# A change to a kernel

A Trainium2 kernel in raw Bass. Each change is traced through the code before it is run; then its result is given, and at the end why.

## The inputs

The reference program's inputs, by name, type and shape:

~~~text
L0_attn_x: float32 [16, 512, 256]
L0_attn_wq: float32 [256, 256]
L0_attn_bq: float32 [256]
L0_attn_wk: float32 [256, 256]
L0_attn_bk: float32 [256]
L0_attn_wv: float32 [256, 256]
L0_attn_bv: float32 [256]
L0_attn_wbeta: float32 [256, 16]
L0_attn_bbeta: float32 [16]
L0_attn_wo: float32 [256, 256]
L0_attn_bo: float32 [256]
L0_attn_w1: float32 [256, 1024]
L0_attn_b1: float32 [1024]
L0_attn_w2: float32 [1024, 256]
L0_attn_b2: float32 [256]
L0_attn_ln1_scale: float32 [256]
L0_attn_ln2_scale: float32 [256]
L0_ffn_weight: float32 [256, 256]
L0_ffn_disha: float32 [64, 256]
~~~

## The kernel

This version passes the check below. Parts that the changes do not touch are left out, as marked.

~~~python
from contextlib import ExitStack
import concourse.bass as bass
from concourse import mybir
F32 = mybir.dt.float32
F16 = mybir.dt.float16
ALU = mybir.AluOpType
ACT = mybir.ActivationFunctionType
P = 128
B, S, D, H, FF = 16, 512, 256, 16, 1024
E = D // H
C = 32
CHUNKS = S // C
G4 = 4
BG = B // G4
KT = D // P
MT = FF // P
Q4 = 4
HH = 2
UN = BG * KT * HH
LN = B * KT * HH
SEL = P // LN
Q2 = Q4 // SEL
RH = G4 // 2
HN = RH * P
EPS_LN, EPS_RMS, EPS_K = 1e-5, 1e-6, 1e-6
# ... lines 26 to 43 left out
    def bank(self, name):
        return self.banks[self.at[name][1]]
    def count(self, name, which, p):
        ph, b, before, _, _ = self.at[name]
        total = before[which]
        for other, times in self.done(ph, p):
            total = total + times * self.per[other][b][which]
        return total
    def on_free(self, name, p):
        _, b, _, last, _ = self.at[name]
        which = 1 if last[-1] == "A" else 2
        return self.sems[which][b], self.count(name, which, p)
    def on_filled(self, name, p):
        return self.sems[0][self.at[name][1]], self.count(name, 0, p) + 1
    def on_act(self, name, p):
        return self.sems[1][self.at[name][1]], self.count(name, 1, p) + 1
    def on_dve(self, name, p):
        return self.sems[2][self.at[name][1]], self.count(name, 2, p) + 1
    def filled(self, name):
        return self.sems[0][self.at[name][1]]
    def act_read(self, name):
        return self.sems[1][self.at[name][1]]
    def dve_read(self, name):
        return self.sems[2][self.at[name][1]]
class Steps:
    def __init__(self):
        self.n = 0
    def one(self):
        self.n += 1
        return 1
def gated_delta_block(nc, A):
    x, out = A["L0_attn_x"], A["out"]
    ctx = ExitStack()
    with ctx:
        def sb(name, shape, dt=F32):
            return ctx.enter_context(nc.sbuf_tensor(name, shape, dt))
        def sem(name):
            return ctx.enter_context(nc.semaphore(name))
# ... lines 82 to 121 left out
        regI = sb("regI", [P, 4 * part])
# ... lines 123 to 136 left out
        def head_blocks(name):
            flat = sb(name, [P, HH * (bw + E)], F16)
            blocks = flat[:, 0:HH * bw].rearrange("p (h z u n) -> p h z u n", h=HH, z=2, n=P)
            diag = flat[:, :].rearrange("p (h w) -> p h w", h=HH)[:, :, 0:bw].rearrange("p h (v n) -> p h v n", n=P)
            return flat, blocks, diag
# ... lines 142 to 153 left out
        ps = [ctx.enter_context(nc.psum_tensor(f"ps{i}", [P, 512], F32)) for i in range(8)]
# ... lines 155 to 157 left out
        setup_dve, setup_pe, blocks_clear = sem("setup_dve"), sem("setup_pe"), sem("blocks_clear")
        setup_low = sem("setup_low")
        x_loaded, stats_ready, sd1_ready = sem("x_loaded"), sem("stats_ready"), sem("sd1_ready")
        ms_ready, sd2_ready, hs_ready = sem("ms_ready"), sem("sd2_ready"), sem("hs_ready")
# ... lines 162 to 186 left out
        def rota(tag, banks, phases, done):
            return Rota(banks, *[[sem(f"{tag}{w}{i}") for i in range(len(banks))]
                                 for w in ("_filled", "_act_read", "_dve_read")], phases, done)
        def floor0(v):
            return max(v, 0) if type(v) is int else v
        def capped(v, top):
            return min(v, top) if type(v) is int else v
        def before_cd(ph, c):
            if ph == "D3":
                return [("D3", c), ("D1", capped(c + 1, CHUNKS)), ("T", capped(c + 2, CHUNKS)),
                        ("D2", capped(c + 1, CHUNKS))]
            if ph == "D1":
                return [("D3", c), ("D1", c), ("T", capped(c + 1, CHUNKS)), ("D2", c)]
            if ph == "T":
                return [("D3", floor0(c - 1)), ("D1", c), ("T", c), ("D2", floor0(c - 1))]
            return [("D3", c), ("D1", c + 1), ("T", capped(c + 2, CHUNKS)), ("D2", c)]
        ra = rota("a", [ps[4], ps[5]], {"A": a_fills}, lambda ph, c: [("A", c)])
        rd = rota("d", [ps[6], ps[7]], {"D3": d3_fills, "D1": d1_fills, "T": t_fills, "D2": d2_fills}, before_cd)
        def tokens(ap, c, b):
            return ap.rearrange("(r b) t d -> b t r d", b=BG)[b, bass.ds(c * C, C), :, :]
        def mm3(out_, lh, rh, first, last=True, skip=False):
            passes = ((0, 0), (0, 1), (1, 0))
            for n, (a, b) in enumerate(passes):
                ins = nc.tensor.matmul(out_, lh(a), rh(b), start=first and n == 0,
                                       stop=last and n == 2, skip_group_check=skip)
            return ins
        def turn64(out_, in_, hp):
            if hp.start == 0:
                return nc.tensor.transpose(out_[hp], in_, ident[hp, hp])
            return nc.tensor.matmul(out_[hp], in_, ident[hp, hp], start=True, stop=True)
        def sp_load_a(sp, c, first=False):
            if not first:
                sp.wait_ge(*ra.on_filled("hT1", c - 1))
            for b in range(BG):
                sp.dma_start(xa[b * C:(b + 1) * C, :, :], tokens(x, c, b)).then_inc(x_loaded, 16)
        def sp_load_d(sp, d, k):
            for b in range(BG):
                sp.dma_start(xd[b * C:(b + 1) * C, k, :, :], tokens(x, d, b)).then_inc(xd_loaded, 16)
        def sp_store(sp, d, k):
            sp.wait_ge(*rd.on_dve("ff0", d))
            sp.wait_ge(*rd.on_dve("ff1", d))
            for b in range(BG):
                sp.dma_start(tokens(out, d, b), xd[b * C:(b + 1) * C, k, :, :]).then_inc(out_stored, 16)
            sp.wait_ge(out_stored, d * (16 * BG) + 16 * BG)
            sp.sem_inc(xd_free, 1)
# ... lines 232 to 254 left out
        def pe_beta(pe, a):
            pe.wait_ge(*ra.on_free("beta", a))
            for t in range(KT):
                ins = mm3(ra.bank("beta")[:, :], lambda z: wbeta[:, z, t, :], lambda z: hf[:, z, t, :],
                          t == 0, t == KT - 1)
            ins.then_inc(ra.filled("beta"), 1)
        def pe_norms(pe, a):
            for g in range(KT):
                n = f"ks{g}"
                pe.wait_ge(*ra.on_act(f"k{g}", a))
                pe.wait_ge(*ra.on_free(n, a))
                for r in range(G4):
                    ins = nc.tensor.matmul(ra.bank(n)[:, r * 8:(r + 1) * 8], ksq[:, g, r * P:(r + 1) * P],
                                           head_col[:, :, :].rearrange("p q h -> p (q h)"), start=True, stop=True)
                ins.then_inc(ra.filled(n), 1)
        def pe_norms_back(pe, a):
            for g in range(KT):
                n = f"kr{g}"
                pe.wait_ge(rn_ready, a * KT + g + 1)
                pe.wait_ge(*ra.on_free(n, a))
                for r in range(G4):
                    ins = nc.tensor.transpose(ra.bank(n)[:, r * P:(r + 1) * P], ksq[:, g, r * P:(r + 1) * P],
                                              ident[:, :])
                ins.then_inc(ra.filled(n), 1)
        def pe_gram(pe, a, r):
            pe.wait_ge(kblk_ready, a * G4 + r + 1)
            for g in range(KT):
                n = f"G{r}{g}"
                pe.wait_ge(*ra.on_free(n, a))
                for b in range(BG):
                    u = g * BG + b
                    ins = mm3(ra.bank(n)[:, b * P:(b + 1) * P],
                              lambda z: kblk[:, z, u, :, :].rearrange("p q t -> p (q t)"),
                              lambda z: kqm[:, r % 2, z, u, :, :, :].rearrange("p h a t -> p (h a t)"), True)
                ins.then_inc(ra.filled(n), 1)
        def pe_lanes(pe, a, fills):
# ... lines 291 to 301 left out
        def pe_lanes_beta(pe, a):
            pe.wait_ge(beta_ready, a + 1)
            pe.wait_ge(*ra.on_free("LB", a))
            pe.sem_inc(pe_passed, 1)
            for s in reversed(range(SEL)):
                hp = slice(s * LN, (s + 1) * LN)
                ins = turn64(ra.bank("LB")[:, 0:R64], beta_j[hp, :], hp)
            ins.then_inc(ra.filled("LB"), 1)
# ... lines 310 to 321 left out
        def pe_ksqs(pe, c, k, r):
            pe.wait_ge(sblk_ready, c * G4 + r + 1)
            pe.wait_ge(o_ready, floor0(c * G4 + r - 1))
            for b in range(BG):
                for g in range(KT):
                    u = b * KT + g
                    t0 = (r * BG + b) * C
                    ins = mm3(xbank[r % 2][:, u * 2 * C:(u + 1) * 2 * C], lambda z: sblk[:, z, u, :],
                              lambda z: kq[:, z, k, :, g, t0:t0 + C], u == 0, u == BG * KT - 1, True)
            ins.then_inc(ksqs_done, 1)
        def pe_u(pe, c, r):
# ... lines 333 to 336 left out
            for b in range(BG):
                for g in range(KT):
                    for hh in range(HH):
                        u = (b * KT + g) * HH + hh
                        ins = mm3(ubank[:, u * E:(u + 1) * E],
                                  lambda z: tblk[:, z, u, :, :].rearrange("p q i -> p (q i)"),
                                  lambda z: rr16[:, z, r % 2, b * KT + g, hh * E:(hh + 1) * E], True)
            ins.then_inc(u_filled, 1)
        def pe_s_and_o(pe, c, k, r):
            pe.wait_ge(ublk_ready, c * G4 + r + 1)
            pe.wait_ge(p_ready, c * G4 + r + 1)
            for b in range(BG):
                for g in range(KT):
                    for hh in range(HH):
                        u = (b * KT + g) * HH + hh
                        s = ((r * BG + b) * KT + g) * E
                        ins = mm3(state[:, s:s + E], lambda z: kjb[:, hh, z, g * BG + b, :],
                                  lambda z: uc[:, r % 2, z, u * E:(u + 1) * E], False, True, True)
            ins.then_inc(ds_done, 1)
            for b in range(BG):
                for g in range(KT):
                    for hh in range(HH):
                        s = (b * KT + g) * 2 * C + C
                        ins = mm3(xbank[r % 2][:, s:s + C], lambda z: ub[:, hh, z, b * KT + g, :],
                                  lambda z: pt[:, z, k, g, r * BG + b, hh, :], False, True, True)
            ins.then_inc(o_filled, 1)
        def add_row(out_, which):
            nc.tensor.matmul(out_, ones_row[:, :], bias_rows[:, 0, which, :], start=True, stop=False)
            nc.tensor.matmul(out_, ones_row[:, :], bias_rows[:, 1, which, :], start=False, stop=False)
        def pe_out_proj(pe, d, h):
# ... lines 367 to 409 left out
        def pe_ffn(pe, d):
            for h in range(2):
# ... lines 412 to 419 left out
                ins.then_inc(rd.filled(n), 1)
        def pe_chunk(pe, c, k, t=True, a=True, d=True, o=True):
            if a:
                pe_project(pe, c + 1, "k")
# ... lines 424 to 493 left out
        def row_halves(bank):
            return bank[:, :].rearrange("p (r t n) -> p t r n", r=RH, t=KT)
        def col_halves(tile, z, h):
            return tile[:, z, :, h * HN:(h + 1) * HN].rearrange("p t (r n) -> p t r n", r=RH)
        def act_norm1(act, a):
            act.wait_ge(stats_ready, a + 1)
            nc.scalar.activation(sd1[:, :], mv[:, :, 1], ACT.Sqrt, bias=eps_ln[:, 0:1]).then_inc(sd1_ready, 1)
        def act_norm2(act, a):
            act.wait_ge(ms_ready, a + 1)
            nc.scalar.activation(sd2[:, :], ms[:, :], ACT.Sqrt).then_inc(sd2_ready, 1)
        def act_turned(act, a):
            for h in range(2):
                n = f"hT{h}"
                act.wait_ge(*ra.on_filled(n, a))
                nc.scalar.activation(col_halves(hf, 0, h), row_halves(ra.bank(n)),
                                     ACT.Copy).then_inc(ra.act_read(n), 1)
        def act_keys(act, a):
            act.wait_ge(kn_split, a)
            for g in range(KT):
                n = f"k{g}"
                bias = qkv_bias[:, 0, g:g + 1]
                act.wait_ge(*ra.on_filled(n, a))
                nc.scalar.activation(kraw[:, g, :], ra.bank(n)[:, :], ACT.Identity, bias=bias)
                nc.scalar.activation(ksq[:, g, :], ra.bank(n)[:, :], ACT.Square,
                                     bias=bias).then_inc(ra.act_read(n), 1)
        def act_queries(act, a, k):
            for g in range(KT):
                n = f"q{g}"
                act.wait_ge(*ra.on_filled(n, a))
                nc.scalar.activation(kq[:, 0, k, 1, g, :], ra.bank(n)[:, :], ACT.Identity,
                                     bias=qkv_bias[:, 1, g:g + 1]).then_inc(ra.act_read(n), 1)
        def act_norms(act, a):
            for g in range(KT):
                n = f"ks{g}"
                act.wait_ge(*ra.on_filled(n, a))
                nc.scalar.activation(sdk[:, g, :], ra.bank(n)[:, 0:G4 * 8], ACT.Sqrt).then_inc(ra.act_read(n), 1)
        def act_values(act, a, k):
            for g in range(KT):
                n = f"v{g}"
                act.wait_ge(*ra.on_filled(n, a))
                nc.scalar.activation(vf[:, k, g, :], ra.bank(n)[:, :], ACT.Identity,
                                     bias=qkv_bias[:, 2, g:g + 1]).then_inc(ra.act_read(n), 1)
        def act_beta(act, a):
            act.wait_ge(*ra.on_filled("beta", a))
            act.wait_ge(beta_ready, a)
            nc.scalar.activation(beta_f[:, :], ra.bank("beta")[:, :], ACT.Identity, bias=beta_bias[:, 0:1],
                                 scale=0.5).then_inc(ra.act_read("beta"), 1)
        def act_tanh(act, a):
            act.wait_ge(*ra.on_act("beta", a))
            nc.scalar.activation(beta_f[:, :], beta_f[:, :], ACT.Tanh).then_inc(tanh_ready, 1)
        def act_keys_high(act, a, k):
            for g in range(KT):
                act.wait_ge(*ra.on_dve(f"kr{g}", a))
                nc.scalar.activation(kq[:, 0, k, 0, g, :], kraw[:, g, :], ACT.Copy).then_inc(knhi_ready, 1)
        def act_gram(act, a, r):
            for g in range(KT):
                n = f"G{r}{g}"
                act.wait_ge(*ra.on_filled(n, a))
                src = ra.bank(n)[:, :].rearrange("p (b h s) -> p b h s", b=BG, h=HH)[:, :, :, 0:C]
                dst = gram.rearrange("p (b g h) i -> p b g h i", b=B, g=KT)
                nc.scalar.activation(dst[:, r * BG:(r + 1) * BG, g, :, :], src,
                                     ACT.Copy).then_inc(ra.act_read(n), 1)
        def act_p_high(act, a, k, r):
            act.wait_ge(*ra.on_dve(f"G{r}0", a))
            act.wait_ge(*ra.on_dve(f"G{r}1", a))
            nc.scalar.activation(p_part(0, k, r), ptmp[:, :, :, :], ACT.Copy).then_inc(phi_ready, 1)
        def p_part(z, k, r):
            return pt[:, z, k, :, r * BG:(r + 1) * BG, :, :].rearrange("p g b h i -> p g (b h) i")
        def act_lanes(act, a):
            act.wait_ge(inv_ready, a)
            for i8 in range(4):
                n = f"LA{i8}"
                act.wait_ge(*ra.on_filled(n, a))
                nc.scalar.activation(al[:, i8 * 8:i8 * 8 + 8, :, :].rearrange("p i q j -> p (i q j)"),
                                     ra.bank(n)[:, :], ACT.Copy).then_inc(ra.act_read(n), 1)
            act.wait_ge(*ra.on_filled("LB", a))
            nc.scalar.activation(bl[:, :, :].rearrange("p q j -> p (q j)"), ra.bank("LB")[:, 0:R64],
                                 ACT.Copy).then_inc(ra.act_read("LB"), 1)
        def act_state(act, c):
            act.wait_ge(ds_done, c * G4)
            nc.scalar.activation(st[:, 0, :], state[:, :], ACT.Copy).then_inc(sh_ready, 1)
        def act_t(act, c):
            for i8 in range(4):
                n = f"TF{i8}"
                act.wait_ge(*rd.on_filled(n, c))
                nc.scalar.activation(tt[:, 0, :, i8 * 8:i8 * 8 + 8].rearrange("p l i -> p i l"),
                                     rd.bank(n)[:, :].rearrange("p (i l) -> p i l", i=8),
                                     ACT.Copy).then_inc(rd.act_read(n), 1)
        def act_t_blocks(act, c, r):
            act.wait_ge(u_filled, c * G4 + r)
            if r == 0:
                act.wait_ge(*rd.on_act("TF3", c))
            for q in range(Q4):
                ins = nc.scalar.activation(tblk[:, 0, :, q, :], tt[:, 0, r * UN:(r + 1) * UN, :], ACT.Copy,
                                           scale=quad_col[:, q:q + 1])
            ins.then_inc(thi_ready, 1)
        def act_r(act, c, r):
            act.wait_ge(rj_ready, c * G4 + r + 1)
            nc.scalar.activation(rr16[:, 0, r % 2, :, :], rj[:, :, :], ACT.Copy).then_inc(rh_ready, 1)
        def act_u(act, c, r):
            act.wait_ge(u_filled, c * G4 + r + 1)
            nc.scalar.activation(uc[:, r % 2, 0, :], ubank[:, 0:UN * E], ACT.Copy).then_inc(uh_ready, 1)
        def act_o(act, c, r, d):
            act.wait_ge(o_filled, c * G4 + r + 1)
            if d:
                act.wait_ge(*rd.on_filled(f"x1{r // RH}", c - 1))
            src = xbank[r % 2][:, :].rearrange("p (b g s) -> p g b s", b=BG, g=KT)[:, :, :, C:2 * C]
            dst = of[:, 0, r, :, :].rearrange("p g (b t) -> p g b t", b=BG)
            nc.scalar.activation(dst, src, ACT.Copy).then_inc(oh_ready, 1)
        def act_layer_norm(act, d, k):
            act.wait_ge(xd_loaded, d * (16 * BG) + 16 * BG)
            for r in range(G4):
                ins = nc.scalar.activation(x1[:, r, :], xd[:, k, r, :], ACT.Identity, bias=nmr[:, k, r:r + 1],
                                           scale=rsd[:, k, r:r + 1])
            ins.then_inc(lnx_ready, 1)
        def act_squares(act, d):
            for r in range(G4):
                act.wait_ge(*rd.on_dve(f"x1{r // RH}", d))
                nc.scalar.activation(ge[:, r // 2, r % 2, :], x1[:, r, :], ACT.Square,
                                     accum_out=ssq[:, r:r + 1]).then_inc(ssq_ready, 1)
            act.wait_ge(ssq_ready, (d + 1) * G4)
            nc.scalar.activation(sdr[:, :], ssq[:, :], ACT.Sqrt, bias=eps_rms[:, 0:1],
                                 scale=1.0 / D).then_inc(sdr_ready, 1)
        def act_turned_d(act, d, tag):
            for h in range(2):
                n = f"{tag}{h}"
                act.wait_ge(*rd.on_filled(n, d))
                nc.scalar.activation(col_halves(hd, 0, h), row_halves(rd.bank(n)),
                                     ACT.Copy).then_inc(rd.act_read(n), 1)
# ... lines 623 to 637 left out
        def act_norm_y(act, d):
            act.wait_ge(y_stats, d + 1)
            nc.scalar.activation(sdy[:, :], mv2[:, :, 1], ACT.Sqrt, bias=eps_ln[:, 0:1]).then_inc(sdy_ready, 1)
        def act_chunk(act, c, k, t=True, a=True, d=True, o=True):
            act_state(act, c)
            if a:
# ... lines 644 to 713 left out
        V = nc.vector
        def dve_keep_norm(dve, n, k, d):
            if d:
                dve.wait_ge(lnx_ready, n - 1)
            V.tensor_copy(rsd[:, k, :], rstd[:, :])
            V.scalar_tensor_tensor(out=nmr[:, k, :], in0=mv[:, :, 0], scalar=-1.0, in1=rstd[:, :],
                                   op0=ALU.mult, op1=ALU.mult).then_inc(dve_step, own.one())
            dve.wait_ge(dve_step, own.n)
        def dve_norm1(dve, a):
            dve.wait_ge(x_loaded, a * (16 * BG) + 16 * BG)
            for r in range(G4):
                V.bn_stats(bn6[:, r, :], xa[:, r, :]).then_inc(dve_step, own.one())
            dve.wait_ge(dve_step, own.n)
            for r in range(G4):
                ins = V.bn_aggr(mv[:, r, :], bn6[:, r, :])
            ins.then_inc(stats_ready, 1)
        def dve_norm2(dve, a):
            dve.wait_ge(sd1_ready, a + 1)
            V.reciprocal(rstd[:, :], sd1[:, :]).then_inc(dve_step, own.one())
            dve.wait_ge(dve_step, own.n)
            V.tensor_tensor(ms[:, :], mv[:, :, 1], rstd[:, :], ALU.mult).then_inc(dve_step, own.one())
            dve.wait_ge(dve_step, own.n)
            V.tensor_tensor(ms[:, :], ms[:, :], rstd[:, :], ALU.mult).then_inc(dve_step, own.one())
            dve.wait_ge(dve_step, own.n)
            V.tensor_scalar(ms[:, :], ms[:, :], EPS_RMS, None, ALU.add).then_inc(ms_ready, 1)
        def dve_norm3(dve, a):
            dve.wait_ge(sd2_ready, a + 1)
            V.reciprocal(rr[:, :], sd2[:, :]).then_inc(dve_step, own.one())
            dve.wait_ge(dve_step, own.n)
            V.tensor_tensor(rr[:, :], rr[:, :], rstd[:, :], ALU.mult).then_inc(dve_step, own.one())
            dve.wait_ge(dve_step, own.n)
            for r in range(G4):
                V.tensor_scalar(xa[:, r, :], xa[:, r, :], mv[:, r, 0:1], rr[:, r:r + 1],
                                ALU.subtract, ALU.mult).then_inc(hs_ready, 1)
        def dve_turned(dve, a):
            for h in range(2):
                n = f"hT{h}"
                dve.wait_ge(*ra.on_act(n, a))
                V.tensor_tensor(col_halves(hf, 1, h), row_halves(ra.bank(n)), col_halves(hf, 0, h),
                                ALU.subtract).then_inc(ra.dve_read(n), 1)
        def dve_queries(dve, a, k):
            for g in range(KT):
                n = f"q{g}"
                dve.wait_ge(*ra.on_act(n, a))
                V.scalar_tensor_tensor(out=kq[:, 1, k, 1, g, :], in0=ra.bank(n)[:, :],
                                       scalar=qkv_bias[:, 1, g:g + 1], in1=kq[:, 0, k, 1, g, :],
                                       op0=ALU.add, op1=ALU.subtract).then_inc(ra.dve_read(n), 1)
# ... lines 761 to 770 left out
        def dve_beta(dve, a):
            dve.wait_ge(tanh_ready, a + 1)
            V.tensor_scalar(beta_f[:, :], beta_f[:, :], 0.5, 0.5, ALU.mult, ALU.add).then_inc(dve_step, own.one())
            dve.wait_ge(dve_step, own.n)
            V.transpose(beta_t[:, :, :].rearrange("p b t -> p (b t)"), beta_f[:, :]).then_inc(dve_step, own.one())
            dve.wait_ge(dve_step, own.n)
            V.tensor_copy(beta_j[:, :].rearrange("p (b g) -> p b g", g=KT * HH),
                          beta_t[:, :, 0:KT * HH]).then_inc(beta_ready, 1)
        def dve_keys(dve, a):
            for g in range(KT):
                n = f"kr{g}"
                dve.wait_ge(*ra.on_filled(n, a))
                V.tensor_tensor(kraw[:, g, :], kraw[:, g, :], ra.bank(n)[:, :], ALU.mult).then_inc(ra.dve_read(n), 1)
        def dve_keys_low(dve, a, k):
            dve.wait_ge(knhi_ready, a * KT + KT)
            V.tensor_tensor(kq[:, 1, k, 0, :, :], kraw[:, :, :], kq[:, 0, k, 0, :, :],
                            ALU.subtract).then_inc(kn_split, 1)
            dve.wait_ge(kn_split, a + 1)
        def dve_key_blocks(dve, a, k, r, first=False):
            if not (first and r < 2):
                dve.wait_ge(*ra.on_filled(f"G{(r - 2) % G4}1", a if r >= 2 else a - 1))
            for z in range(2):
                src = kq[:, z, k, :, :, r * P:(r + 1) * P].rearrange("p w g (b t) -> p w g b t", b=BG)
                for hh in range(HH):
                    V.tensor_scalar(kqm[:, r % 2, z, :, hh, :, :].rearrange("p (g b) w t -> p w g b t", g=KT), src,
                                    par_col[:, hh:hh + 1], None, ALU.mult)
            if not (first and r == 0):
                dve.wait_ge(*ra.on_filled(f"G{(r - 1) % G4}1", a if r else a - 1))
            src = kq[:, :, k, 0, :, r * P:(r + 1) * P].rearrange("p z g (b t) -> p z g b t", b=BG)
            for q in range(Q4):
                ins = V.tensor_scalar(kblk[:, :, :, q, :].rearrange("p z (g b) t -> p z g b t", g=KT), src,
                                      quad_col[:, q:q + 1], None, ALU.mult)
            ins.then_inc(kblk_ready, 1)
        def dve_p_mask(dve, a, r):
            dve.wait_ge(p_ready, a * G4 + r)
            for g in range(KT):
                n = f"G{r}{g}"
                dve.wait_ge(*ra.on_act(n, a))
                src = ra.bank(n)[:, :].rearrange("p (u s) -> p u s", s=2 * C)[:, :, C:2 * C]
                V.tensor_tensor(ptmp[:, g, :, :], src, causal[:, :].unsqueeze(1).to_broadcast([P, BG * HH, C]),
                                ALU.mult).then_inc(ra.dve_read(n), 1)
        def dve_p_low(dve, a, k, r):
            dve.wait_ge(phi_ready, a * G4 + r + 1)
            V.tensor_tensor(p_part(1, k, r), ptmp[:, :, :, :], p_part(0, k, r), ALU.subtract).then_inc(p_ready, 1)
        def dve_state(dve, c):
            dve.wait_ge(sh_ready, c + 1)
            V.tensor_tensor(st[:, 1, :], state[:, :], st[:, 0, :], ALU.subtract).then_inc(dve_step, own.one())
            dve.wait_ge(dve_step, own.n)
        def dve_s_blocks(dve, c, r):
            dve.wait_ge(ksqs_done, c * G4 + r)
            for z in range(2):
                src = st[:, z, r * P:(r + 1) * P].rearrange("p (u d) -> p u d", d=E)
                ins = V.tensor_tensor(sblk[:, z, :, :].rearrange("p u (h d) -> p u h d", d=E),
                                      src.unsqueeze(2).to_broadcast([P, BG * KT, 2 * Q4, E]),
                                      head_mask[:, :, :].unsqueeze(1).to_broadcast([P, BG * KT, 2 * Q4, E]),
                                      ALU.mult)
            ins.then_inc(sblk_ready, 1)
# ... lines 828 to 837 left out
        def dve_t_blocks(dve, c, r):
            dve.wait_ge(u_filled, c * G4 + r)
            for q in range(Q4):
                ins = V.tensor_scalar(tblk[:, 1, :, q, :], tt[:, 1, r * UN:(r + 1) * UN, :], quad_col[:, q:q + 1],
                                      None, ALU.mult)
            ins.then_inc(tlo_ready, 1)
        def dve_r(dve, c, k, r):
            dve.wait_ge(ksqs_done, c * G4 + r + 1)
            src = xbank[r % 2][:, :].rearrange("p (b g s) -> p b g s", b=BG, g=KT)[:, :, :, 0:C]
            val = vf[:, k, :, r * P:(r + 1) * P].rearrange("p g (b t) -> p b g t", b=BG)
            V.tensor_tensor(rf[:, :, :].rearrange("p (b g) t -> p b g t", b=BG), val, src,
                            ALU.subtract).then_inc(dve_step, own.one())
            dve.wait_ge(dve_step, own.n)
            V.transpose(rj[:, :, :].rearrange("p u t -> p (u t)"),
                        rf[:, :, :].rearrange("p u t -> p (u t)")).then_inc(rj_ready, 1)
        def dve_r_low(dve, c, r):
            dve.wait_ge(rh_ready, c * G4 + r + 1)
            V.tensor_tensor(rr16[:, 1, r % 2, :, :], rj[:, :, :], rr16[:, 0, r % 2, :, :],
                            ALU.subtract).then_inc(r_ready, 1)
# ... lines 857 to 876 left out
        def dve_o(dve, c, r):
            dve.wait_ge(oh_ready, c * G4 + r + 1)
            src = xbank[r % 2][:, :].rearrange("p (b g s) -> p g b s", b=BG, g=KT)[:, :, :, C:2 * C]
            dst = of[:, :, r, :, :].rearrange("p z g (b t) -> p z g b t", b=BG)
            V.tensor_tensor(dst[:, 1], src, dst[:, 0], ALU.subtract).then_inc(o_ready, 1)
        def dve_x1(dve, d, h):
            dve.wait_ge(lnx_ready, d + 1)
            n = f"x1{h}"
            dve.wait_ge(*rd.on_filled(n, d))
            rs = slice(h * RH, (h + 1) * RH)
            V.tensor_tensor(x1[:, rs, :], rd.bank(n)[:, :].rearrange("p (r d) -> p r d", r=RH), x1[:, rs, :],
                            ALU.add).then_inc(rd.dve_read(n), 1)
        def dve_residual(dve, d, k):
            dve.wait_ge(*rd.on_dve("x10", d))
            dve.wait_ge(*rd.on_dve("x11", d))
            V.tensor_tensor(xd[:, k, :, :], xd[:, k, :, :], x1[:, :, :], ALU.add).then_inc(dve_step, own.one())
        def dve_rms(dve, d):
            dve.wait_ge(sdr_ready, d + 1)
            V.reciprocal(rdr[:, :], sdr[:, :]).then_inc(dve_step, own.one())
            dve.wait_ge(dve_step, own.n)
            for r in range(G4):
                V.tensor_scalar(x1[:, r, :], x1[:, r, :], rdr[:, r:r + 1], None, ALU.mult).then_inc(hs1_ready, 1)
        def dve_turned_d(dve, d, tag):
            for h in range(2):
                n = f"{tag}{h}"
                dve.wait_ge(*rd.on_act(n, d))
                V.tensor_tensor(col_halves(hd, 1, h), row_halves(rd.bank(n)), col_halves(hd, 0, h),
                                ALU.subtract).then_inc(rd.dve_read(n), 1)
        def dve_gelu(dve, d, fills):
            for m2 in fills:
                dve.wait_ge(*rd.on_act(f"w11{m2}", d))
                ms2 = slice(m2 * 2, m2 * 2 + 2)
                V.tensor_tensor(gg[:, 1, ms2, :], ge[:, m2 % 2, :, :], gg[:, 0, ms2, :],
                                ALU.subtract).then_inc(gl_ready[1], 1)
        def dve_y(dve, d, k, h):
            n = f"w2{h}"
            dve.wait_ge(*rd.on_filled(n, d))
            rs = slice(h * RH, (h + 1) * RH)
            V.tensor_tensor(xd[:, k, rs, :], rd.bank(n)[:, :].rearrange("p (r d) -> p r d", r=RH), xd[:, k, rs, :],
                            ALU.add).then_inc(rd.dve_read(n), 1)
            dve.wait_ge(*rd.on_dve(n, d))
            for r in range(h * RH, (h + 1) * RH):
                V.bn_stats(bn6d[:, r, :], xd[:, k, r, :]).then_inc(dve_step, own.one())
        def dve_y_stats(dve, d):
            dve.wait_ge(dve_step, own.n)
            for r in range(G4):
                ins = V.bn_aggr(mv2[:, r, :], bn6d[:, r, :])
            ins.then_inc(y_stats, 1)
        def dve_y_norm(dve, d, k):
            dve.wait_ge(sdy_ready, d + 1)
            V.reciprocal(rdy[:, :], sdy[:, :]).then_inc(dve_step, own.one())
            dve.wait_ge(dve_step, own.n)
            for r in range(G4):
                V.tensor_scalar(x1[:, r, :], xd[:, k, r, :], mv2[:, r, 0:1], rdy[:, r:r + 1],
                                ALU.subtract, ALU.mult).then_inc(hs2_ready, 1)
        def dve_out(dve, d, k):
            for h in range(2):
                n = f"ff{h}"
                dve.wait_ge(*rd.on_filled(n, d))
                rs = slice(h * RH, (h + 1) * RH)
                V.tensor_tensor(xd[:, k, rs, :], rd.bank(n)[:, :].rearrange("p (r d) -> p r d", r=RH), xd[:, k, rs, :],
                                ALU.add).then_inc(rd.dve_read(n), 1)
        def dve_chunk(dve, c, k, t=True, a=True, d=True, o=True):
            n, l = c + 1, c - 1
            dve_state(dve, c)
# ... lines 942 to 953 left out
            if a:
                dve_keys_low(dve, n, 1 - k)
                dve_key_blocks(dve, n, 1 - k, 0)
            if d:
                dve_x1(dve, l, 0)
# ... lines 959 to 962 left out
            if a:
                dve_key_blocks(dve, n, 1 - k, 1)
                dve_p_mask(dve, n, 0)
            if d:
                dve_turned_d(dve, l, "h1")
            if not d:
                dve_p_low(dve, n, 1 - k, 0)
            if a:
                dve_key_blocks(dve, n, 1 - k, 2)
                dve_p_mask(dve, n, 1)
            if not d:
                dve_p_low(dve, n, 1 - k, 1)
            if a:
                dve_key_blocks(dve, n, 1 - k, 3)
                dve_p_mask(dve, n, 2)
                dve_keep_norm(dve, n, 1 - k, d)
                dve_beta(dve, n)
            if not d:
                dve_p_low(dve, n, 1 - k, 2)
            if a:
                dve_p_mask(dve, n, 3)
            if not d:
                dve_p_low(dve, n, 1 - k, 3)
            dve_r(dve, c, k, 0)
            dve_r_low(dve, c, 0)
            dve_s_blocks(dve, c, 1)
            dve_kj(dve, c, k, 0)
            dve_r(dve, c, k, 1)
            dve_r_low(dve, c, 1)
            dve_t(dve, c)
            dve_t_blocks(dve, c, 0)
            dve_s_blocks(dve, c, 2)
            dve_u(dve, c, 0)
            dve_t_blocks(dve, c, 1)
            dve_kj(dve, c, k, 1)
            dve_o(dve, c, 0)
            dve_u(dve, c, 1)
            dve_t_blocks(dve, c, 2)
            dve_r(dve, c, k, 2)
            dve_r_low(dve, c, 2)
            dve_s_blocks(dve, c, 3)
            if d:
                dve_y(dve, l, 1 - k, 0)
            dve_kj(dve, c, k, 2)
            dve_o(dve, c, 1)
            dve_u(dve, c, 2)
            dve_t_blocks(dve, c, 3)
            if d:
                dve_gelu(dve, l, [0, 1])
            if t:
                dve_norm1(dve, c + 2)
            dve_r(dve, c, k, 3)
            dve_r_low(dve, c, 3)
            if d:
                dve_gelu(dve, l, [2, 3])
            if t:
                dve_norm2(dve, c + 2)
            dve_kj(dve, c, k, 3)
            dve_o(dve, c, 2)
            dve_u(dve, c, 3)
            if t:
                dve_norm3(dve, c + 2)
            dve_o(dve, c, 3)
            if t:
                dve_turned(dve, c + 2)
            if d:
                dve_y(dve, l, 1 - k, 1)
                dve_y_stats(dve, l)
        def pool_p_low(pool, a, k, r):
            pool.wait_ge(phi_ready, a * G4 + r + 1)
            nc.gpsimd.tensor_tensor(p_part(1, k, r), ptmp[:, :, :, :], p_part(0, k, r),
                                    ALU.subtract).then_inc(p_ready, 1)
        def pool_gelu(pool, d, m2):
            pool.wait_ge(*rd.on_act(f"w10{m2}", d))
            ms2 = slice(m2 * 2, m2 * 2 + 2)
            nc.gpsimd.tensor_tensor(gg[:, 1, ms2, :], ge[:, m2 % 2, :, :], gg[:, 0, ms2, :],
                                    ALU.subtract).then_inc(gl_ready[0], 1)
        def pool_chunk(pool, c, k, a=True, d=True):
            for r in range(G4):
                if a and d:
                    pool_p_low(pool, c + 1, 1 - k, r)
                if d:
                    pool_gelu(pool, c - 1, r)
            if a:
                pool_inverse(pool, c + 1)
        def pool_inverse(pool, a, first=False):
            g = nc.gpsimd
            if not first:
                pool.wait_ge(*rd.on_filled("TF2", a - 1))
                pool.wait_ge(*rd.on_filled("TF3", a - 1))
            pool.wait_ge(*ra.on_act("LA3", a))
            pool.wait_ge(*ra.on_act("LA2", a))
            pool.wait_ge(*ra.on_act("LB", a))
            beta_i = bl[:, :, :].rearrange("p q i -> p i q")
            g.tensor_tensor(al[:, :, :, :], al[:, :, :, :], beta_i.unsqueeze(3).to_broadcast([P, C, Q2, C]),
                            ALU.mult).then_inc(pool_step, pown.one())
            g.memset(tl[:, :, :, :].rearrange("p i q m -> p (i q m)"), 0.0).then_inc(pool_step, pown.one())
            pool.wait_ge(pool_step, pown.n)
            tflat = tl[:, :, :, :].rearrange("p i q m -> p (i q m)")
            for q in range(Q2):
                diag = tflat[:, q * C:q * C + (C - 1) * (Q2 * C + 1) + 1:Q2 * C + 1]
                ins = g.tensor_copy(diag, bl[:, q, :])
            ins.then_inc(pool_step, pown.one())
            pool.wait_ge(pool_step, pown.n)
            for j in range(C - 1):
                rows, cols = C - 1 - j, j + 1
                tmp = prod[:, 0:rows * Q2 * cols].rearrange("p (i q m) -> p i q m", i=rows, q=Q2)
                shape = [P, rows, Q2, cols]
                g.tensor_tensor(tmp, al[:, j + 1:C, :, j:j + 1].to_broadcast(shape),
                                tl[:, j:j + 1, :, 0:cols].to_broadcast(shape), ALU.mult).then_inc(pool_step, pown.one())
                pool.wait_ge(pool_step, pown.n)
                dst = tl[:, j + 1:C, :, 0:cols]
                last = g.tensor_tensor(dst, dst, tmp, ALU.subtract)
                if j == C - 2:
                    last.then_inc(inv_ready, 1)
                else:
                    last.then_inc(pool_step, pown.one())
                    pool.wait_ge(pool_step, pown.n)
        stage_a, stage_t = regI[:, 0:2 * part], regI[:, 2 * part:4 * part]
        w1_in = stage_a[:, 0:KT * FF].rearrange("p (t n) -> p t n", t=KT)
        w2_in = stage_a[:, KT * FF:KT * FF + MT * D].rearrange("p (t n) -> p t n", t=MT)
        sq_in = stage_t[:, 0:6 * KT * D].rearrange("p (w t n) -> p w t n", w=6, t=KT)
        dish = stage_t[:, 3072:3072 + D]
        wb_in = stage_t[:, 3328:3328 + KT * H].rearrange("p (t h) -> p t h", t=KT)
        wb_pad = stage_t[:, 3584:3584 + KT * P].rearrange("p (t h) -> p t h", t=KT)
        def rows(ap):
            return ap.rearrange("(t p) n -> p t n", p=P)
        loads_a = [(sq_in[:, 0], rows(A["L0_attn_wk"])), (sq_in[:, 1], rows(A["L0_attn_wq"])),
                   (sq_in[:, 2], rows(A["L0_attn_wv"])), (wb_in, rows(A["L0_attn_wbeta"])),
                   (ln_cols[:, 0, :], A["L0_attn_ln1_scale"].rearrange("(t p) -> p t", p=P))]
        for i, w in enumerate(("bk", "bq", "bv")):
            loads_a.append((qkv_bias[:, i, :], A[f"L0_attn_{w}"].rearrange("(t p) -> p t", p=P)))
        loads_b = [(sq_in[:, 4], rows(A["L0_ffn_weight"])), (w1_in, rows(A["L0_attn_w1"])),
                   (w2_in, rows(A["L0_attn_w2"])), (sq_in[:, 3], rows(A["L0_attn_wo"])),
                   (dish[0:R64, :], A["L0_ffn_disha"]), (dish[R64:P, :], A["L0_ffn_disha"]),
                   (ln_cols[:, 1, :], A["L0_attn_ln2_scale"].rearrange("(t p) -> p t", p=P)),
                   (b1_cols[:, :], A["L0_attn_b1"].rearrange("(t p) -> p t", p=P)),
                   (bias_in[:, 0, :], A["L0_attn_bo"].rearrange("(a n) -> a n", a=1)),
                   (bias_in[:, 1, :], A["L0_attn_b2"].rearrange("(a n) -> a n", a=1))]
        bb = A["L0_attn_bbeta"].rearrange("(g q h a) -> g q h a", g=KT, q=Q4, a=1)
        late = [(beta_bias[q * C + g * HH:q * C + (g + 1) * HH, :], bb[g, q]) for g in range(KT) for q in range(Q4)]
        block = ctx.enter_context(nc.Block())
        @block.sync
        def _(sp):
            sp_load_a(sp, 0, True)
            for dst, src in loads_a:
                sp.dma_start(dst, src, allow_slow_non_contiguous=True).then_inc(wa_loaded, 16)
            sp.wait_ge(setup_pool, 1)
            for dst, src in late:
                sp.dma_start(dst, src).then_inc(wa_loaded, 16)
            for dst, src in loads_b:
                sp.dma_start(dst, src, allow_slow_non_contiguous=True).then_inc(wb_loaded, 16)
            sp_load_a(sp, 1)
            sp_load_d(sp, 0, 0)
            sp_load_d(sp, 1, 1)
            sp_load_a(sp, 2)
            sp_load_a(sp, 3)
            with sp.Fori(1, CHUNKS // 2 - 1) as p:
                for c, k in ((p * 2, 0), (p * 2 + 1, 1)):
                    sp_store(sp, c - 2, k)
                    sp_load_d(sp, c, k)
                    sp_load_a(sp, c + 2)
            for c in range(CHUNKS - 2, CHUNKS + 2):
                sp_store(sp, c - 2, c % 2)
                if c < CHUNKS:
                    sp_load_d(sp, c, c % 2)
        @block.gpsimd
        def _(pool):
            g = nc.gpsimd
            g.memset(beta_bias[:, :], 0.0).then_inc(setup_pool, 1)
            for t in (ident, quad_col, head_col, causal):
                t2 = t[:, :] if len(t.shape) == 2 else t[:, :, :]
                ins = g.memset(t2, 0.0 if t is ident else 1.0)
            for t, v in ((eps_ln, EPS_LN), (eps_rms, EPS_RMS), (ones_row, 1.0)):
                ins = g.memset(t[:, :], v)
            ins.then_inc(pool_step, pown.one())
            pool.wait_ge(pool_step, pown.n)
            g.affine_select(out=ident[:, :], in_=ident[:, :], compare_op=ALU.not_equal, fill=1.0, base=0,
                                 pattern=[[-1, P]], channel_multiplier=1).then_inc(pool_step, pown.one())
            pool.wait_ge(pool_step, pown.n)
            hc = head_col[:, :, :].rearrange("p q h -> p (q h)")
            g.affine_select(out=hc, in_=hc, compare_op=ALU.is_ge, fill=0.0, base=0,
                                 pattern=[[-E, 8]], channel_multiplier=1).then_inc(pool_step, pown.one())
            pool.wait_ge(pool_step, pown.n)
            g.affine_select(out=hc, in_=hc, compare_op=ALU.is_ge, fill=0.0, base=E - 1,
                                 pattern=[[E, 8]], channel_multiplier=-1).then_inc(pool_step, pown.one())
            pool.wait_ge(pool_step, pown.n)
            g.affine_select(out=quad_col[:, :], in_=quad_col[:, :], compare_op=ALU.is_ge, fill=0.0, base=0,
                                 pattern=[[-C, Q4]], channel_multiplier=1).then_inc(pool_step, pown.one())
            pool.wait_ge(pool_step, pown.n)
            g.affine_select(out=quad_col[:, :], in_=quad_col[:, :], compare_op=ALU.is_ge, fill=0.0,
                                 base=C - 1, pattern=[[C, Q4]], channel_multiplier=-1).then_inc(pool_step, pown.one())
            pool.wait_ge(pool_step, pown.n)
            for q in range(Q4):
                c = causal[q * C:(q + 1) * C, :]
                g.affine_select(out=c, in_=c, compare_op=ALU.is_ge, fill=0.0, base=0,
                                     pattern=[[1, C]], channel_multiplier=-1).then_inc(pool_step, pown.one())
                pool.wait_ge(pool_step, pown.n)
            g.tensor_tensor(par_col[:, :], head_col[:, 0, :], head_col[:, 1, :], ALU.add).then_inc(pool_step, pown.one())
            for q in range(2, Q4):
                pool.wait_ge(pool_step, pown.n)
                g.tensor_tensor(par_col[:, :], par_col[:, :], head_col[:, q, :],
                                ALU.add).then_inc(pool_step, pown.one())
            hb = hc.unsqueeze(2).to_broadcast([P, 8, E])
            g.tensor_copy(head_mask[:, :, :], hb)
            g.tensor_copy(quad_mask[:, :, :], quad_col[:, :].unsqueeze(2).to_broadcast([P, Q4, E])
                          ).then_inc(setup_pool, 1)
            pool.wait_ge(setup_act, 2)
            pool.wait_ge(setup_dve, 3)
            g.tensor_tensor(wo[:, 1, :, :], sq_in[:, 3], wo[:, 0, :, :], ALU.subtract)
            g.tensor_tensor(wffn[:, 1, :, :], sq_in[:, 5], wffn[:, 0, :, :], ALU.subtract)
            g.tensor_tensor(bias_rows[:, 1, :, :], bias_in[:, :, :], bias_rows[:, 0, :, :], ALU.subtract)
            pool.wait_ge(setup_act, 3)
            g.tensor_tensor(w1[:, 1, :, :], w1_in, w1[:, 0, :, :], ALU.subtract)
            pool.wait_ge(setup_act, 4)
            g.tensor_tensor(w2[:, 1, :, :], w2_in, w2[:, 0, :, :], ALU.subtract).then_inc(setup_low, 1)
            pool.wait_ge(setup_low, 1)
            pool.wait_ge(pool_step, pown.n)
            pool.sem_clear(pool_step)
            pown.n = 0
            for r in range(G4):
                pool_p_low(pool, 0, 0, r)
            pool_inverse(pool, 0, True)
            pool_chunk(pool, 0, 0, d=False)
            pool_chunk(pool, 1, 1)
            pool.wait_ge(pool_step, pown.n)
            pool.sem_clear(pool_step)
            pown.n = 0
            with pool.Fori(1, CHUNKS // 2 - 1) as p:
                pool_chunk(pool, p * 2, 0)
                pool_chunk(pool, p * 2 + 1, 1)
                pool.wait_ge(pool_step, pown.n)
                pool.sem_clear(pool_step)
                pown.n = 0
            pool_chunk(pool, CHUNKS - 2, 0)
            pool_chunk(pool, CHUNKS - 1, 1, a=False)
            for m2 in range(4):
                pool_gelu(pool, CHUNKS - 1, m2)
        @block.scalar
        def _(act):
            act_norm1(act, 0)
            act_norm2(act, 0)
            act.wait_ge(setup_dve, 1)
            for w in range(3):
                nc.scalar.activation(wqkv[:, 0, w, :, :], sq_in[:, w], ACT.Copy)
            nc.scalar.activation(wbeta[:, 0, :, :], wb_pad, ACT.Copy).then_inc(setup_act, 1)
            act_turned(act, 0)
            act_keys(act, 0)
            act_queries(act, 0, 0)
            act_norms(act, 0)
            act.wait_ge(setup_dve, 3)
            nc.scalar.activation(wo[:, 0, :, :], sq_in[:, 3], ACT.Copy)
            nc.scalar.activation(wffn[:, 0, :, :], sq_in[:, 5], ACT.Copy)
            nc.scalar.activation(bias_rows[:, 0, :, :], bias_in[:, :, :], ACT.Copy).then_inc(setup_act, 1)
            act_values(act, 0, 0)
            nc.scalar.activation(w1[:, 0, :, :], w1_in, ACT.Copy).then_inc(setup_act, 1)
            nc.scalar.activation(w2[:, 0, :, :], w2_in, ACT.Copy).then_inc(setup_act, 1)
            act_beta(act, 0)
            act_tanh(act, 0)
            act_keys_high(act, 0, 0)
            for r in range(G4):
                act_gram(act, 0, r)
                act_p_high(act, 0, 0, r)
            act_lanes(act, 0)
            act_norm1(act, 1)
            act_norm2(act, 1)
            act_turned(act, 1)
            act_chunk(act, 0, 0, d=False, o=False)
            act_chunk(act, 1, 1, o=False)
            with act.Fori(1, CHUNKS // 2 - 1) as p:
                act_chunk(act, p * 2, 0)
                act_chunk(act, p * 2 + 1, 1)
            act_chunk(act, CHUNKS - 2, 0, t=False)
            act_chunk(act, CHUNKS - 1, 1, t=False, a=False)
            last = CHUNKS - 1
            act_norm_y(act, last - 1)
            act_turned_d(act, last - 1, "h2")
            act_layer_norm(act, last, 1)
            act_squares(act, last)
            act_turned_d(act, last, "h1")
            act_gelu(act, last, 0, range(4))
            act_gelu(act, last, 1, range(4))
            act_norm_y(act, last)
            act_turned_d(act, last, "h2")
        @block.tensor
        def _(pe):
            pe.wait_ge(setup_pool, 2)
            pe.wait_ge(blocks_clear, 1)
            nc.tensor.matmul(state[:, :], kjb[:, 0, 0, 0, :], kjb[:, 0, 0, 0:4, :].rearrange("p u n -> p (u n)"),
                             start=True, stop=True)
            pe_turn(pe, 0)
            pe.wait_ge(setup_dve, 2)
            pe_project(pe, 0, "k")
            pe_project(pe, 0, "q")
            pe.wait_ge(wb_loaded, 16 * len(loads_b))
            for t in range(KT):
                for o in range(KT):
                    ins = nc.tensor.transpose(ps[6][:, (t * KT + o) * P:(t * KT + o + 1) * P],
                                              sq_in[:, 4, o, t * P:(t + 1) * P], ident[:, :])
            ins.then_inc(setup_pe, 1)
            pe_norms(pe, 0)
            pe_project(pe, 0, "v")
            pe_norms_back(pe, 0)
            pe_beta(pe, 0)
            for r in range(G4):
                pe_gram(pe, 0, r)
            pe_lanes(pe, 0, range(4))
            pe_lanes_beta(pe, 0)
            pe_turn(pe, 1)
            pe_chunk(pe, 0, 0, d=False, o=False)
            pe_chunk(pe, 1, 1, o=False)
            with pe.Fori(1, CHUNKS // 2 - 1) as p:
                pe_chunk(pe, p * 2, 0)
                pe_chunk(pe, p * 2 + 1, 1)
            pe_chunk(pe, CHUNKS - 2, 0, t=False)
            pe_chunk(pe, CHUNKS - 1, 1, t=False, a=False)
            last = CHUNKS - 1
            pe_turn_d(pe, last - 1, "h2", hs2_ready)
            pe_ffn(pe, last - 1)
            pe_out_proj(pe, last, 0)
            pe_out_proj(pe, last, 1)
            pe_turn_d(pe, last, "h1", hs1_ready)
            for h in range(2):
                pe_w1(pe, last, h, range(4))
                for r in range(RH):
                    pe_w2(pe, last, h, r, 0)
                    pe_w2(pe, last, h, r, 1)
            pe_turn_d(pe, last, "h2", hs2_ready)
            pe_ffn(pe, last)
        @block.vector
        def _(dve):
            V.memset(wb_pad.rearrange("p t h -> p (t h)"), 0.0).then_inc(dve_step, own.one())
            V.memset(kjb_flat[:, :], 0.0)
            V.memset(ub_flat[:, :], 0.0).then_inc(blocks_clear, 1)
            dve.wait_ge(blocks_clear, 1)
            dve.wait_ge(setup_pool, 2)
            dve_norm1(dve, 0)
            dve.wait_ge(wa_loaded, 16 * (len(loads_a) + len(late)))
            V.tensor_scalar(beta_bias[:, :], beta_bias[:, :], 0.5, None, ALU.mult)
            for t in range(KT):
                for w in range(3):
                    V.tensor_scalar(sq_in[:, w, t, :], sq_in[:, w, t, :], ln_cols[:, 0, t:t + 1], None, ALU.mult)
                src = wb_in[:, t, :].rearrange("p (g q h) -> p q g h", g=KT, q=Q4)
                dst = wb_pad[:, t, :].rearrange("p (q s) -> p q s", q=Q4)[:, :, 0:4].rearrange(
                    "p q (g h) -> p q g h", g=KT)
                ins = V.tensor_scalar(dst, src, ln_cols[:, 0, t:t + 1], None, ALU.mult)
            ins.then_inc(setup_dve, 1)
            dve_norm2(dve, 0)
            dve_norm3(dve, 0)
            dve_keep_norm(dve, 0, 0, False)
            dve.wait_ge(setup_act, 1)
            for w in range(3):
                V.tensor_tensor(wqkv[:, 1, w, :, :], sq_in[:, w], wqkv[:, 0, w, :, :], ALU.subtract)
            V.tensor_tensor(wbeta[:, 1, :, :], wb_pad, wbeta[:, 0, :, :], ALU.subtract).then_inc(setup_dve, 1)
            dve_turned(dve, 0)
            dve_queries(dve, 0, 0)
            dve.wait_ge(wb_loaded, 16 * len(loads_b))
            for t in range(KT):
                V.tensor_scalar(w1_in[:, t, :], w1_in[:, t, :], ln_cols[:, 1, t:t + 1], None, ALU.mult)
            dve.wait_ge(setup_pe, 1)
            for t in range(KT):
                ins = V.tensor_tensor(sq_in[:, 5, t, :], ps[6][:, t * D:(t + 1) * D], dish, ALU.add)
            ins.then_inc(setup_dve, 1)
            dve_norms(dve, 0)
            dve_keys(dve, 0)
            dve_beta(dve, 0)
            dve_keys_low(dve, 0, 0)
            for r in range(G4):
                dve_key_blocks(dve, 0, 0, r, True)
                dve_p_mask(dve, 0, r)
            dve_norm1(dve, 1)
            dve_norm2(dve, 1)
            dve_norm3(dve, 1)
            dve_turned(dve, 1)
            dve_chunk(dve, 0, 0, d=False, o=False)
            dve_chunk(dve, 1, 1, o=False)
            dve.wait_ge(dve_step, own.n)
            dve.sem_clear(dve_step)
            own.n = 0
            with dve.Fori(1, CHUNKS // 2 - 1) as p:
                dve_chunk(dve, p * 2, 0)
                dve_chunk(dve, p * 2 + 1, 1)
                dve.wait_ge(dve_step, own.n)
                dve.sem_clear(dve_step)
                own.n = 0
            dve_chunk(dve, CHUNKS - 2, 0, t=False)
            dve_chunk(dve, CHUNKS - 1, 1, t=False, a=False)
            last = CHUNKS - 1
            dve_y_norm(dve, last - 1, 0)
            dve_turned_d(dve, last - 1, "h2")
            dve_out(dve, last - 1, 0)
            dve_x1(dve, last, 0)
            dve_x1(dve, last, 1)
            dve_residual(dve, last, 1)
            dve_rms(dve, last)
            dve_turned_d(dve, last, "h1")
            dve_y(dve, last, 1, 0)
            dve_gelu(dve, last, range(4))
            dve_y(dve, last, 1, 1)
            dve_y_stats(dve, last)
            dve_y_norm(dve, last, 1)
            dve_turned_d(dve, last, "h2")
            dve_out(dve, last, 1)
_INS = ['L0_attn_x', 'L0_attn_wq', 'L0_attn_bq', 'L0_attn_wk', 'L0_attn_bk', 'L0_attn_wv', 'L0_attn_bv',
        'L0_attn_wbeta', 'L0_attn_bbeta', 'L0_attn_wo', 'L0_attn_bo', 'L0_attn_w1', 'L0_attn_b1', 'L0_attn_w2',
        'L0_attn_b2', 'L0_attn_ln1_scale', 'L0_attn_ln2_scale', 'L0_ffn_weight', 'L0_ffn_disha']
def kernel(**inputs):
    import numpy as _np
    import concourse.bacc as _bacc
    from concourse import mybir as _mybir
    from concourse.bass_utils import run_bass_kernel_spmd as _run
    nc = _bacc.Bacc("TRN2", target_bir_lowering=False, num_devices=1)
    arrays, args = {}, {}
    for name in _INS:
        a = _np.ascontiguousarray(inputs[name])
        arrays[f"in_{name}_dram"] = a
        args[name] = nc.dram_tensor(f"in_{name}_dram", a.shape, _mybir.dt.from_np(a.dtype), kind="ExternalInput").ap()
    args["out"] = nc.dram_tensor("out_0_dram", (16, 512, 256), _mybir.dt.float32, kind="ExternalOutput").ap()
    gated_delta_block(nc, args)
    r = _run(nc, [arrays], core_ids=[0])
    return r.results[0]["out_0_dram"]
~~~

## The check

Each version is built for the chip and then run in the instruction-level simulator with its race detector on. The run must end, and the outputs must be finite and agree with the reference within bounds. A version can fail by a data race, a semaphore race, a deadlock, NaN or inf, wrong values, a read of memory that it has not written, or a refusal by the build. The simulator fills memory that was never written with NaN and refuses most reads of bytes that still belong to an earlier tile. The race detector takes semaphore waits and drains, with what follows from them, as order. Queue order serves between TensorE's matmuls and transposes, except in the row-tile case below; on another engine it does not order a compute instruction's write after an earlier compute instruction's read, whatever the distance. It also counts as data races, when nothing orders them, two engines on one PSUM bank and 32-partition quadrant, reads included; two matmuls from different row tiles of one tiling mode into one bank and quadrant; and two Pool instructions in which different Q7 cores both read or both write the same 16 partitions, the cores being counted from each operand's start partition. A wait on an engine's compute instruction covers its earlier compute instructions. Most reads of SBUF or PSUM bytes last written under another tensor's name are refused, padding included.

## Change 1, to the kernel above

~~~diff
--- before.py
+++ after.py
@@ -1180,8 +1180,6 @@
             pool.wait_ge(pool_step, pown.n)
             pool.sem_clear(pool_step)
             pown.n = 0
-            for r in range(G4):
-                pool_p_low(pool, 0, 0, r)
             pool_inverse(pool, 0, True)
             pool_chunk(pool, 0, 0, d=False)
             pool_chunk(pool, 1, 1)
@@ -1221,6 +1219,8 @@
             act_tanh(act, 0)
             act_keys_high(act, 0, 0)
             for r in range(G4):
+                if r == 1:
+                    act.wait_ge(setup_low, 1)
                 act_gram(act, 0, r)
                 act_p_high(act, 0, 0, r)
             act_lanes(act, 0)
@@ -1327,9 +1327,13 @@
             dve_keys(dve, 0)
             dve_beta(dve, 0)
             dve_keys_low(dve, 0, 0)
-            for r in range(G4):
+            dve_key_blocks(dve, 0, 0, 0, True)
+            for r in range(1, G4):
                 dve_key_blocks(dve, 0, 0, r, True)
-                dve_p_mask(dve, 0, r)
+                dve_p_mask(dve, 0, r - 1)
+                dve_p_low(dve, 0, 0, r - 1)
+            dve_p_mask(dve, 0, G4 - 1)
+            dve_p_low(dve, 0, 0, G4 - 1)
             dve_norm1(dve, 1)
             dve_norm2(dve, 1)
             dve_norm3(dve, 1)
~~~

### Trace

1. Hunks.
 - Pool: the loop `pool_p_low(pool, 0, 0, r)` goes; it waited on `phi_ready`, read `ptmp` and `p_part(0,0,r)`, wrote `p_part(1,0,r)` and incremented `p_ready` four times.
 - ScalarE: at r == 1 it adds `act.wait_ge(setup_low, 1)`.
 - VectorE: `dve_key_blocks` moves one round ahead of `dve_p_mask`, and `dve_p_low(0, 0, r)` follows each mask; buffers `kqm`, `kblk`, `ptmp`, `pt`.

2. Do the `p_ready` totals still match? Chunk 0 needs four increments: `dve_p_low` gives them for r = 0..3. Chunk 1 comes from `if not d: dve_p_low(dve, n, 1 - k, r)` in `dve_chunk(0)`, reaching 8. Chunk 2 comes from `pool_chunk(pool, 1, 1)`, `if a and d`, giving 9 to 12. Pool's first increment waits for `phi_ready` 9, which needs `act_p_high(2,0)`, which needs the masks of chunk 2, whose `dve_p_mask` waited for `p_ready` 8. The counts agree, and the changeover of incrementing engines is ordered.

3. Can the new VectorE order deadlock? `key_blocks(0)`: no waits, `kblk_ready` 1. `key_blocks(1)`: the first wait is skipped, the second is G01 filled. `pe_gram(0)` needs `kblk_ready` 1, and its two fills use the two `ra` banks, with earlier readers `dve_keys` and `act_beta` already queued ahead; `dve_beta` itself waited for tanh. It fills without mask 0. `p_mask(0)` waits `p_ready` 0 and the ScalarE reads of G00, G01, for which `act_gram(0,0)` has no new wait. `p_low(0)` waits `phi_ready` 1; `act_p_high(0)` needs only masks G00, G01.

4. Middle trip, r = 2: `key_blocks(2)` waits G01 (filled) and G11. G11 needs `kblk_ready` 2, already given, and banks freed by mask 0, already done. `p_mask(1)` waits `p_ready` 1, given by `p_low(0)`, then `act_gram(0,1)`, behind the new `setup_low` wait. Last: `key_blocks(3)` needs G21, freed by mask 1; `p_mask(3)` waits `p_ready` 3; `p_low(3)` waits `phi_ready` 4 from `act_p_high(3)`. Each wait has its supplier earlier.

5. Does ScalarE's new wait close a cycle? Pool increments `setup_low` after `setup_act` 2, 3, 4 and `setup_dve` 3. ScalarE issues its fourth `setup_act` before `act_beta`; VectorE gives `setup_dve` 3 before `dve_norms`. No dependence on Gram work. One increment exists, so the value 1 has a single meaning.

6. Is a buffer overwritten early? `kblk` has one copy: `key_blocks(r)` writes it after G(r-1)1 is filled, which ends those reads. `kqm` uses r % 2 and waits for G(r-2)1. `ptmp`: mask r follows `p_ready` r (so `p_low(r-1)` finished reading) and `phi_ready` r, waited in `p_low(r-1)`, covers ScalarE's read. The Trainium skill's VectorE page warns that same-engine read-after-write is unsafe without a semaphore; `ptmp` into `p_low` goes through mask increment, ScalarE wait, `phi_ready`, VectorE wait. Covered.

7. Which order did the removed Pool loop carry besides data? Pool ran it after `setup_low`, so `p_ready` held masks 1..3, and so `act_lanes` writing `al`, behind Pool's reads of the staging in `regI`. The views of `regI` are in the omitted lines. If `al` or `gram` overlay `w1_in` or `sq_in`, ScalarE's later writes are now behind `setup_low` from r = 1. `act_gram(0,0)` and `act_p_high(0)` were outside that order before too.

8. Does `p_low(0)` write staged bytes without `setup_low`? It writes `pt[:, 1, 0]`; where `pt` is allocated is not printed. Nothing printed places it in `regI`, so no collision is shown.

9. Pool afterwards: `pool_inverse(0, True)` waits for LA2, LA3, LB and follows Pool's own `setup_low` wait, so `tl` over staging is ordered. `pool_step` was cleared before and is not used by `pool_p_low`.

10. Later writers of `pt` k = 0: Pool's chunk 2 write follows `phi_ready` 9, ordered behind VectorE's chunk 0 writes by step 2. Operands of `dve_p_low` are SBUF tensors, a form already used for chunk 1.

11. Weighing: no fault follows from the printed lines. The riskiest access is ScalarE's `al` write over staging Pool may still read; `act.wait_ge(setup_low, 1)` closes it. The remaining doubt is the hidden layout in step 8. Forecast: it should pass.

Verdict before the run: it passes the check (chance of passing: 87 in 100).

### Result

The version passed the check.

## Why change 1 passed

A near version failed with a data race:

~~~text
RaceCondition: Single-core race (core 0)
WRITE(regI) without proper synchronization with prior op READ(regI) which is Pool instruction #28, but this WRITE is only synchronized with Pool instructions through #27.
Prior Instruction I-391 :  PL TensorTensor wait:S[setup_dve]>=3 out=[dt.float16@wo_set+512:[[1024, 128], [1, 512]]] in=[dt.float32@regI_set+5632:[[8192, 128], [1, 512]], dt.float16@wo_set:[[1024, 128], [1, 512]]] op=AluOpType.subtract 
[cut]
~~~

From that version to this one:

~~~diff
--- before.py
+++ after.py
@@ -1220,4 +1220,6 @@
             act_keys_high(act, 0, 0)
             for r in range(G4):
+                if r == 1:
+                    act.wait_ge(setup_low, 1)
                 act_gram(act, 0, r)
                 act_p_high(act, 0, 0, r)
~~~

The place most easily broken is the set-up staging in `regI`, which Pool is still reading for `wo[:, 1, :, :]`, `wffn`, `w1` and `w2` while the chunk 0 Gram work begins. In the old code the `pool_p_low(pool, 0, 0, r)` loop stood behind those reads, so each `p_ready` increment carried their completion to `dve_p_mask`, and through the mask to ScalarE's later work. Moving the subtraction to VectorE removes that carrier.

`act.wait_ge(setup_low, 1)` at r == 1 puts it back: `setup_low` is incremented by Pool's last set-up subtraction, and by the check's rule a wait on an engine's compute instruction covers its earlier compute instructions. The later `act_gram` and `act_lanes` writes therefore follow the reads.

Without those two lines, the near version failed with a WRITE(regI) ordered only through Pool instruction #27, against Pool read #28, whose input is `regI_set` and output `wo_set`: the `wo` subtraction. The printed part of the message does not name the writer; a ScalarE write into `regI` after r == 0, such as `gram` or `al`, is likely. The `p_ready` count also holds: four from VectorE, four in chunk 0, then Pool.

On a chip. No chip run of this version is shown, and a pass in the simulator leaves that open.

The trace in hindsight. The forecast was right. Step 7 decided it: it saw that the removed loop also carried an order for `regI`, and that the new wait replaces it. The near version's message confirms that order was needed. Steps 7 and 8 rested on left-out lines, where `al` and `gram` lie and where `pt` is allocated, and said so; the result settles both doubts for the simulator. Step 7's remark that r = 0 was outside the order before is supported by the old code, where `dve_p_mask` at r = 0 waits for `p_ready` 0. Step 7's sentence that the views of `regI` are in the omitted lines goes too far: the staging views, `w1_in` and `sq_in` among them, are printed, and the places of `al`, `tl`, `gram` and `tt` are left out.

To carry over. When work moves off an engine, list what its removed increments also ordered, here Pool's earlier staging reads before later writes into the same buffer, and find the wait that now carries that order.
